# Graph attention and mean aggregation, each followed by a mixture-of-experts block

A Trainium2 kernel in raw Bass, and a series of changes to it. Each change is traced through the code, then its result is given.

The kernel runs in phases: a graph aggregation over `parts`, a top-2 expert block whose rows are scattered to `sorted_x` and gathered from `sorted_y`, and a last phase with mean aggregation and a top-1 expert block. That last phase is a software pipeline over NB row blocks: in step u the tensor engine sums the neighbours of block u into `ps_a` through `products`, while blocks u - 1, u - 2 and u - 3 are normalised, routed and sent through the second expert layer into `ps_o`. Operands such as `hp` and `xnt` hold a high and a low 16-bit part, and three products per pair restore the precision. Each engine runs its own `step` function, and counting semaphores such as `agg_ready`, `f_ready`, `hp_ready`, `o_half` and `o_read` order the shared buffers.

## The inputs

The reference program's inputs, by name, type and shape:

~~~text
x: float32 [4096, 128]
adj: int32 [4096, 4096]
L0_gnn_W: float32 [128, 128]
L0_gnn_b: float32 [128]
L0_gnn_a: float32 [128, 1]
L0_ffn_gate_w: float32 [128, 16]
L0_ffn_gate_b: float32 [16]
L0_ffn_w1: float32 [16, 128, 256]
L0_ffn_w2: float32 [16, 128, 256]
L0_ffn_w3: float32 [16, 256, 128]
L1_gnn_W: float32 [128, 128]
L1_gnn_b: float32 [128]
L1_ffn_router_w: float32 [32, 128]
L1_ffn_router_b: float32 [32]
L1_ffn_W1: float32 [32, 128, 32]
L1_ffn_b1: float32 [32, 32]
L1_ffn_W2: float32 [32, 32, 128]
L1_ffn_b2: float32 [32, 128]
~~~

## The kernel

This version passes the check below. Parts that the changes do not touch are left out, as marked.

~~~python
from contextlib import ExitStack
import concourse.bass as bass
from concourse import mybir
ALU = mybir.AluOpType
ACT = mybir.ActivationFunctionType
AX = mybir.AxisListType
F32 = mybir.dt.float32
BF16 = mybir.dt.bfloat16
F16 = mybir.dt.float16
F8 = mybir.dt.float8e4
I32 = mybir.dt.int32
U32 = mybir.dt.uint32
U8 = mybir.dt.uint8
RMAX = bass.bass_isa.ReduceOp.max
ds = bass.ds
P = 128
F8_ONE = 56
EPS = 1e-5
SHIFT = 64.0
S_X = 4096.0
S_W = 256.0
S_H = 64.0
NEVER = 2.0 ** 100
class Steps:
    def __init__(self, eng, sem, base=0):
        self.eng, self.sem, self.base, self.n = eng, sem, base, 0
    def then(self, ins):
        ins.then_inc(self.sem, 1)
        self.n += 1
    def wait(self):
        self.eng.wait_ge(self.sem, self.base + self.n)
def over(ap, shape, axis):
    return ap.unsqueeze(axis).to_broadcast(shape)
def build(nc, x, adj_t, g0_w, g0_b, g0_a, gate_w, gate_b, w1, w2, w3, g1_wt, g1_b,
          router_wt, router_b, f_w1, f_b1, f_w2, f_b2, out):
    N, D = x.shape
    NB = N // P
    E0, _, H0 = w1.shape
    E1 = router_wt.shape[1]
    H1 = f_w1.shape[1] // E1
    HC0 = H0 // P
    TOP = 2
    TILES = N * TOP // P + E0
    ROWS = TILES * P
    EH1 = E1 * H1
    KC1 = EH1 // P
    V3 = 3 * (D + 1)
    V2 = 2 * D + 1
    PART = D + 1
    sorted_x = nc.dram_tensor("sorted_x", (ROWS, D), F32).ap()
    sorted_y = nc.dram_tensor("sorted_y", (ROWS, D), F32).ap()
    with ExitStack() as whole:
        def sb(name, shape, dt, ctx=whole):
            return ctx.enter_context(nc.sbuf_tensor(name, shape, dt))
        def ps(name, shape, dt, ctx=whole):
            return ctx.enter_context(nc.psum_tensor(name, shape, dt))
        def sem(name):
            return whole.enter_context(nc.semaphore(name))
        equal_one = sb("equal_one", [P, NB, N], U8)
        xs = sb("xs", [P, NB, D], F32)
        ident = sb("ident", [P, P], F32)
        ident16 = sb("ident16", [P, P], F16)
        before = sb("before", [P, P], BF16)
        ones16 = sb("ones16", [P, P], BF16)
        stats = sb("stats", [P, NB, 6], F32)
        mean = sb("mean", [P, NB], F32)
        rstd = sb("rstd", [P, NB], F32)
        tmp = [sb(f"tmp{i}", [P, NB], F32) for i in range(4)]
        pos = sb("pos", [P, TOP, NB], U32)
        gates = sb("gates", [P, TOP, NB], F32)
        tile_w12 = sb("tile_w12", [1, TILES], I32)
        tile_w3 = sb("tile_w3", [1, TILES], I32)
        def inverse_root(dve, v, r, var, root, t):
            v.then(dve.reciprocal(t, root))
            v.wait()
            v.then(dve.tensor_tensor(t, t, var, ALU.mult))
            v.wait()
            v.then(dve.tensor_tensor(t, t, root, ALU.add))
            v.wait()
            v.then(dve.reciprocal(r, t))
            v.wait()
            v.then(dve.tensor_scalar(r, r, 2.0, None, ALU.mult))
        def row_norms(dve, v, var_ready, root_ready, arrived=None):
            Q = NB // 4
            for q in range(4):
                if arrived:
                    dve.wait_ge(arrived[q], 16)
                with dve.Fori(0, Q) as c:
                    dve.bn_stats(stats[:, ds(c + q * Q, 1), :], xs[:, ds(c + q * Q, 1), :]).then_inc(v.sem, 1)
            v.n += NB
            v.wait()
            v.then(dve.tensor_tensor(mean[:, :], stats[:, :, 1], stats[:, :, 4], ALU.add))
            v.then(dve.tensor_tensor(tmp[2][:, :], stats[:, :, 1], stats[:, :, 4], ALU.subtract))
            v.then(dve.tensor_tensor(tmp[3][:, :], stats[:, :, 2], stats[:, :, 5], ALU.add))
            v.wait()
            v.then(dve.tensor_scalar(mean[:, :], mean[:, :], 0.5, None, ALU.mult))
            v.then(dve.tensor_tensor(tmp[2][:, :], tmp[2][:, :], tmp[2][:, :], ALU.mult))
            v.wait()
            v.then(dve.scalar_tensor_tensor(out=tmp[3][:, :], in0=tmp[2][:, :], scalar=D / 4.0, in1=tmp[3][:, :],
                                            op0=ALU.mult, op1=ALU.add))
            v.wait()
            dve.tensor_scalar(tmp[0][:, :], tmp[3][:, :], 1.0 / D, EPS, ALU.mult, ALU.add).then_inc(var_ready, 1)
            dve.wait_ge(root_ready, 1)
            inverse_root(dve, v, rstd[:, :], tmp[0][:, :], tmp[1][:, :], tmp[2][:, :])
            v.wait()
        attend_ctx = ExitStack()
        parts = sb("parts", [P, NB, V3], BF16, attend_ctx)
        with ExitStack() as ctx:
            G = 4
            w_sb = sb("w_sb", [P, D], F32, ctx)
            b_bc = sb("b_bc", [P, D], F32, ctx)
            a_bc = sb("a_bc", [P, D], F32, ctx)
            zeros = sb("zeros", [P, D], F32, ctx)
            xn = sb("xn", [P, 2, G, D], F32, ctx)
            xnt = sb("xnt", [P, 2, G * P], F32, ctx)
# ... lines 116 to 132 left out
            with nc.Block() as block:
                @block.sync
                def _(sp):
                    q = NB // 4
                    for i in range(4):
                        sp.dma_start(xs[:, i * q:(i + 1) * q, :],
                                     x[i * q * P:(i + 1) * q * P, :].rearrange("(c p) d -> p c d", p=P)).then_inc(x_in[i], 16)
# ... lines 140 to 197 left out
                def _(dve):
# ... lines 199 to 203 left out
                    STEPS = 1
                    with dve.Fori(0, NB // G // 2) as i:
                        for k in range(2):
                            g = i * 2 + k
                            for c in range(G):
                                n = dve.tensor_scalar(xn[:, k, c, :], xs[:, ds(g * G + c, 1), :].rearrange("p a d -> p (a d)"),
                                                      mean[:, ds(g * G + c, 1)], rstd[:, ds(g * G + c, 1)],
                                                      ALU.subtract, ALU.mult)
                            n.then_inc(xn_ready, 1)
                            dve.wait_ge(val_copied, g + 1)
# ... lines 214 to 226 left out
                    dve.wait_ge(weight_ready, 1)
                    v.then(dve.tensor_scalar(hsum[:, :], hsum[:, :], 0.0, None, ALU.not_equal))
                    v.wait()
                    v.then(dve.tensor_tensor(values[:, :, D], values[:, :, D], hsum[:, :], ALU.mult))
# ... lines 231 to 234 left out
                    dve.wait_ge(high_ready, 2)
                    dve.tensor_tensor(values[:, :, :], values[:, :, :], parts[:, :, 0:PART], ALU.subtract).then_inc(mid_ready, 1)
                    dve.wait_ge(mid_ready, 2)
                    dve.tensor_tensor(parts[:, :, 2 * PART:V3], values[:, :, :], parts[:, :, PART:2 * PART], ALU.subtract)
        with ExitStack() as ctx:
            HALF = NB * P // 2
            NST = 3
            stage = [sb(f"stage{i}", [P, HALF], I32, ctx) for i in range(NST)]
            mask = [sb(f"mask{i}", [P, NB * P], U8, ctx) for i in range(2)]
            agg = sb("agg", [P, 2, PART], F32, ctx)
# ... lines 245 to 248 left out
            UN = 6
            NH = 2 * NB
            with nc.Block() as block:
                def load(sp, half, s, wait):
                    if wait is not None:
                        sp.wait_ge(adj_used, wait)
                    sp.dma_start(stage[s][:, :], adj_t[ds(half, 1), :, :].rearrange("a p n -> p (a n)")).then_inc(adj_in[s], 16)
                @block.sync
                def _(sp):
                    for j in range(NST):
                        load(sp, j, j % NST, None)
                    with sp.Fori(0, NH // NST - 1) as i:
                        for s in range(NST):
                            load(sp, i * NST + (s + NST), s, i * NST + (s + 1))
                    for j in range(NH // NST * NST, NH):
                        load(sp, j, j % NST, j - NST + 1)
                @block.tensor
                def _(pe):
                    with pe.Fori(0, NB // 2) as i:
                        for k in range(2):
                            b = i * 2 + k
                            pe.wait_ge(mask_ready, b * 2 + 2)
                            pe.wait_ge(agg_free, b + 1)
                            pe.ldweights(ident16[:, :], tile_position=(0, 0))
                            for c in range(NB):
                                m = pe.matmul(ps_a[:, k, 0:V3], mask[k][:, c * P:(c + 1) * P].bitcast(F8), parts[:, c, :],
                                              start=(c == 0), stop=(c == NB - 1))
                            m.then_inc(agg_ready, 1)
                @block.vector
                def _(dve):
                    dve.sem_inc(agg_free, 2)
                    def masks(half, s, k, part, in_loop_round):
                        dve.wait_ge(adj_in[s], in_loop_round)
                        m = mask[k][:, part * HALF:(part + 1) * HALF]
                        dve.tensor_scalar(m, stage[s][:, :], 0, F8_ONE, ALU.is_gt, ALU.mult).then_inc(mask_ready, 1)
                        dve.tensor_scalar(equal_one[:, :, :].rearrange("p b n -> p (b n)")[:, ds(half * HALF, HALF)],
                                          stage[s][:, :], 1, F8_ONE, ALU.is_equal, ALU.mult).then_inc(adj_used, 1)
                    def finish(b, k, n):
                        dve.wait_ge(agg_ready, b + 1)
                        dve.tensor_reduce(agg[:, k, :], ps_a[:, k, 0:V3].rearrange("p (t f) -> p f t", t=3), AX.X, ALU.add)\
                           .then_inc(agg_free, 1)
                        dve.wait_ge(agg_free, b + 3)
                        dve.tensor_scalar(inv[:, k:k + 1], agg[:, k, D:PART], 1e-30, None, ALU.max).then_inc(v_b, 1)
                        dve.wait_ge(v_b, b * 2 + 1)
                        dve.reciprocal(inv[:, k:k + 1], inv[:, k:k + 1]).then_inc(v_b, 1)
                        dve.wait_ge(v_b, b * 2 + 2)
                        row = xs[:, ds(b, 1), :].rearrange("p a d -> p (a d)")
                        dve.scalar_tensor_tensor(out=row, in0=agg[:, k, 0:D], scalar=inv[:, k:k + 1], in1=row,
                                                 op0=ALU.mult, op1=ALU.add)
                    def halves(b, base_round, h0):
                        raise NotImplementedError
                    def body(b0, rounds, nblocks, first):
                        for j in range(nblocks):
                            for part in range(2):
                                hh = 2 * j + part
                                if part == 0 and not (first and j < 2):
                                    dve.wait_ge(agg_ready, b0 + (j - 1))
                                masks(b0 * 2 + hh, hh % NST, j % 2, part, rounds + 16 * (hh // NST + 1))
                            if not (first and j == 0):
                                finish(b0 + (j - 1), (j - 1) % 2, j)
# ... lines 309 to 314 left out
                def _(pool):
                    pool.wait_ge(agg_ready, NB)
                @block.scalar
                def _(act):
                    act.wait_ge(agg_ready, NB)
        attend_ctx.close()
        with ExitStack() as ctx:
            G = 4
            TOPK_LOW = -3e38
# ... lines 324 to 354 left out
            with nc.Block() as block:
                @block.sync
                def _(sp):
                    sp.dma_start(gw[:, :], gate_w).then_inc(gate_in, 16)
                    sp.dma_start(gb[:, :], gate_b.partition_broadcast(P)).then_inc(gate_in, 16)
                @block.gpsimd
                def _(pool):
# ... lines 362 to 370 left out
                    for c in range(NB):
                        for k in range(TOP):
                            pool.indirect_dma_start(out=sorted_x, out_offset=bass.IndirectOffsetOnAxis(ap=pos[:, k, c:c + 1], axis=0),
                                                    in_=xn[:, c, :], in_offset=None).then_inc(scattered, 16)
                    pool.wait_ge(scattered, 16 * TOP * NB)
                @block.scalar
                def _(act):
                    act.wait_ge(var_ready, 1)
                    act.activation(tmp[1][:, :], tmp[0][:, :], ACT.Sqrt).then_inc(root_ready, 1)
                    with act.Fori(0, NB // G // 2) as i:
                        for k in range(2):
                            act.wait_ge(xt_ready, i * 2 + (k + 1))
                            act.activation(xnt[:, k, :], ps_t[:, k, :], ACT.Copy).then_inc(xt_copied, 1)
                    act.wait_ge(gap_ready, 1)
                    act.activation(gates[:, 1, :], tmp[0][:, :], ACT.Exp).then_inc(ratio_ready, 1)
# ... lines 386 to 405 left out
                def _(dve):
# ... lines 407 to 437 left out
                    dve.tensor_tensor(both[:, :, :].rearrange("p e b -> p b e"), hot[0][:, :, :], hot[1][:, :, :], ALU.add)\
                       .then_inc(both_ready, 1)
                    dve.tensor_tensor(tmp[0][:, :], best[1][:, :], best[0][:, :], ALU.subtract).then_inc(gap_ready, 1)
                    dve.wait_ge(ratio_ready, 1)
                    v.then(dve.tensor_scalar(tmp[1][:, :], gates[:, 1, :], 1.0, None, ALU.add))
# ... lines 443 to 467 left out
                    for k in range(TOP):
# ... lines 469 to 471 left out
                        v.wait()
                        dve.tensor_copy(pos[:, k, :], best[k][:, :]).then_inc(pos_ready, 1)
                    S = [1, TILES, E0]
                    v.then(dve.tensor_tensor(past[:, :, :], over(tile_no[:, :], S, 2), over(cum[0:1, :], S, 1), ALU.is_ge))
# ... lines 476 to 483 left out
        with ExitStack() as ctx:
            UN = 4
# ... lines 486 to 504 left out
            LAST = TILES + 3
            assert TILES % UN == 0
            def in_steps(eng, step):
                for s in range(UN):
                    step(s, s, s)
                with eng.Fori(1, TILES // UN) as i:
                    for j in range(UN):
                        step(i * UN + j, j, None)
                for s in range(TILES, LAST):
                    step(s, s % UN, s)
            def runs(s, known, lag):
                return known is None or 0 <= known - lag < TILES
# ... lines 517 to 523 left out
                    def load(s, j, known):
                        if not runs(s, known, 0):
                            return
                        if known is None:
                            sp.wait_ge(tx_ready, s - (UN - 1))
                        sp.dma_start(xt[:, j, :], sorted_x.rearrange("(t p) d -> t p d", p=P)[ds(s, 1), :, :]
                                     .rearrange("t p d -> p (t d)")).then_inc(row_in[j], 16)
                    in_steps(sp, load)
                @block.gpsimd
                def _(pool):
                    pool.wait_ge(y_copied, TILES)
# ... lines 535 to 554 left out
                    def stored_upto(s, j, known):
                        if known is not None:
                            return (known - 3) // 2 * 16
                        return (s - j) * 8 + (j - 3) // 2 * 16
# ... lines 559 to 563 left out
                    def row_round(s, j, known):
                        return (known // UN + 1) * 16 if known is not None else (s - j) * (16 // UN) + 16
# ... lines 566 to 596 left out
                    def step(s, j, known):
                        if runs(s, known, 1):
                            k = (j - 1) % 2
                            dve.wait_ge(gated, s)
                            dve.tensor_tensor(hid[:, k, :], gate_act[:, k, :], ps_h[:, k, H0:2 * H0], ALU.mult).then_inc(hid_ready, 1)
                        if runs(s, known, 2):
                            k = (j - 2) % 2
                            dve.wait_ge(ht_ready, s - 1)
                            if known is None or known - 2 >= 2:
                                dve.wait_ge(y_ready, s - 3)
                            dve.tensor_copy(hT[:, k, :], ps_ht[:, k, 0:H0]).then_inc(ht_copied, 1)
# ... lines 608 to 610 left out
        with ExitStack() as ctx:
            rows = sb("rows", [P, TOP, NB, D], F32, ctx)
            v_d, var_ready, root_ready = sem("v_d"), sem("var_ready3"), sem("root_ready3")
            gathered = [sem(f"gathered{i}") for i in range(NB)]
# ... lines 615 to 617 left out
            with nc.Block() as block:
                @block.sync
                def _(sp):
                    sp.dma_start(wb[:, :], g1_b.partition_broadcast(P)).then_inc(bias_in, 16)
                @block.gpsimd
                def _(pool):
                    for c in range(NB):
                        for k in range(TOP):
                            pool.indirect_dma_start(out=rows[:, k, c, :], out_offset=None, in_=sorted_y,
                                                    in_offset=bass.IndirectOffsetOnAxis(ap=pos[:, k, c:c + 1], axis=0))\
                                .then_inc(gathered[c], 16)
                @block.scalar
                def _(act):
                    act.wait_ge(var_ready, 1)
                    act.activation(tmp[1][:, :], tmp[0][:, :], ACT.Sqrt).then_inc(root_ready, 1)
                    Q = NB // 4
                    for q in range(4):
                        c = slice(q * Q, (q + 1) * Q)
                        act.wait_ge(xn_ready, (q + 1) * Q)
                        act.activation(parts2[:, c, 0:D], xn[:, c, :], ACT.Copy).then_inc(high_ready, 1)
                @block.vector
                def _(dve):
                    v = Steps(dve, v_d)
                    v.then(dve.memset(parts2[:, :, 2 * D:V2], 1.0))
                    for c in range(NB):
                        dve.wait_ge(gathered[c], 16 * TOP)
                        for k in range(TOP):
                            v.then(dve.scalar_tensor_tensor(out=xs[:, c, :], in0=rows[:, k, c, :], scalar=gates[:, k, c:c + 1],
                                                            in1=xs[:, c, :], op0=ALU.mult, op1=ALU.add))
                            v.wait()
                    row_norms(dve, v, var_ready, root_ready)
                    v.then(dve.tensor_scalar(rstd[:, :], rstd[:, :], S_X, None, ALU.mult))
                    v.wait()
                    base = v.n
                    Q = NB // 4
                    for q in range(4):
                        with dve.Fori(0, Q) as b:
                            dve.tensor_scalar(rows[:, 0, ds(b + q * Q, 1), :].rearrange("p a d -> p (a d)"),
                                              xs[:, ds(b + q * Q, 1), :].rearrange("p a d -> p (a d)"),
                                              mean[:, ds(b + q * Q, 1)], rstd[:, ds(b + q * Q, 1)], ALU.subtract, ALU.mult)\
                               .then_inc(xn_ready, 1)
                    dve.wait_ge(bias_in, 16)
                    dve.wait_ge(xn_ready, NB)
                    dve.tensor_tensor(xs[:, :, :], xs[:, :, :], over(wb[:, :], [P, NB, D], 1), ALU.add)
                    for q in range(4):
                        c = slice(q * Q, (q + 1) * Q)
                        dve.wait_ge(high_ready, q + 1)
                        v.then(dve.tensor_tensor(parts2[:, c, D:2 * D], xn[:, c, :], parts2[:, c, 0:D], ALU.subtract))
        with ExitStack() as ctx:
            def pair(name, rows, cols):
                return sb(name, [rows, 2, cols], F16, ctx)
            mask = sb("mask2", [P, 2, NB * P], U8, ctx)
            wide = {"wt": (P, D), "rt": (P, E1), "f1": (P, EH1), "f2": (P, KC1 * D), "b2": (E1, D)}
            source = {"wt": g1_wt, "rt": router_wt, "f1": f_w1, "f2": f_w2, "b2": f_b2}
            scales = {"wt": S_W, "rt": S_W, "f1": S_W, "f2": S_W, "b2": S_W * S_H}
            raw = {n: sb("raw_" + n, [r, c], F32, ctx) for n, (r, c) in wide.items()}
            two = {n: pair("two_" + n, r, c) for n, (r, c) in wide.items()}
            rb = sb("rb", [P, E1], F32, ctx)
            fb1 = sb("fb1", [P, KC1], F32, ctx)
            never = sb("never", [E1, KC1, P], BF16, ctx)
            falling1 = sb("falling1", [P, E1], F32, ctx)
            total = sb("total", [P, D], F32, ctx)
# ... lines 680 to 692 left out
            others_t = sb("others_t", [E1, P], BF16, ctx)
            hot_t = sb("hot_t", [E1, P], F16, ctx)
            hm = raw["f1"][:, :].rearrange("p (c n) -> p c n", c=KC1)
            hp = sb("hp", [P, 2, KC1, P], F16, ctx)
            fin = sb("fin", [P, 2, D], F32, ctx)
            ps_a = ps("ps_a2", [P, 2, 512], F32, ctx)
# ... lines 699 to 701 left out
            ps_i = ps("ps_i", [P, 4 * P], F16, ctx)
            ps_o = ps("ps_o", [P, 512], F32, ctx)
            names = "w_in const_ready mask_copied agg_ready agg_read norm_ready at_ready at_copied wx_ready var_ready root_ready " \
                    "xn_ready xt_ready xt_copied lg_ready lg_read others_ready ot_ready hot_ready f_ready relu_ready high_ready " \
                    "hp_ready o_half o_read fin_ready weight_high weights_ready scaled".split()
            (w_in, const_ready, mask_copied, agg_ready, agg_read, norm_ready, at_ready, at_copied, wx_ready, var_ready, root_ready,
             xn_ready, xt_ready, xt_copied, lg_ready, lg_read, others_ready, ot_ready, hot_ready, f_ready, relu_ready, high_ready,
             hp_ready, o_half, o_read, fin_ready, weight_high, weights_ready, scaled) = [sem("m_" + n) for n in names]
            own_e = sem("own_e")
            own = {n: sem("own_" + n) for n in "abc"}
            stored = [sem(f"stored_m{i}") for i in range(2)]
            LAST = NB + 3
            CH = KC1 // 2
            W = len(wide)
            def in_steps(eng, step):
                for u in range(4):
                    step(u, u % 2, u)
                with eng.Fori(2, NB // 2) as i:
                    for k in range(2):
                        step(i * 2 + k, k, None)
                for u in range(NB, LAST):
                    step(u, u % 2, u)
            def runs(known, lag):
                return known is None or 0 <= known - lag < NB
            def has(known, lag, before):
                return known is None or known - lag >= before
            with nc.Block() as block:
                @block.sync
# ... lines 730 to 734 left out
                    def step(u, k, known):
                        if runs(known, 3):
                            sp.wait_ge(fin_ready, u - 2)
                            sp.dma_start(out.rearrange("(b p) d -> b p d", p=P)[ds(u - 3, 1), :, :].rearrange("b p d -> p (b d)"),
                                         fin[:, 1 - k, :]).then_inc(stored[1 - k], 16)
# ... lines 740 to 757 left out
                    def step(u, k, known):
                        if runs(known, 0):
                            if has(known, 0, 2):
                                pool.wait_ge(agg_ready, u - 1)
                            pool.tensor_copy(mask[:, k, :].bitcast(F32), equal_one[:, ds(u, 1), :].rearrange("p b n -> p (b n)").bitcast(F32))\
                                .then_inc(mask_copied, 1)
                    in_steps(pool, step)
                @block.scalar
                def _(act):
                    act.wait_ge(w_in, 16 * (W + 2))
                    for n, (r, c) in wide.items():
                        act.activation(two[n][:, 0, :], raw[n][:, :], ACT.Copy, scale=scales[n]).then_inc(weight_high, 1)
                    act.activation(fb1[:, :], fb1[:, :], ACT.Copy, scale=S_H).then_inc(scaled, 1)
                    act.wait_ge(scaled, 1)
                    def step(u, k, known):
                        o = 1 - k
                        def relus(half, n):
                            act.wait_ge(f_ready, n)
                            for c in range(half * CH, (half + 1) * CH):
                                r = act.activation(hm[:, c, :], ps_f[:, half, (c - half * CH) * P:(c - half * CH + 1) * P],
                                                   ACT.Relu, bias=fb1[:, c:c + 1], scale=S_H / (S_X * S_W))
                            r.then_inc(relu_ready, 1)
                            act.wait_ge(relu_ready, n)
                            act.activation(hp[:, 0, half * CH:(half + 1) * CH, :], hm[:, half * CH:(half + 1) * CH, :], ACT.Copy)\
                               .then_inc(high_ready, 1)
                        if runs(known, 2):
                            act.wait_ge(xt_ready, u - 1)
                            act.activation(xnt[:, k, :, :], ps_i[:, 0:2 * P], ACT.Copy).then_inc(xt_copied, 1)
                        if runs(known, 1):
                            act.wait_ge(at_ready, u)
                            act.activation(aggt[:, o, :, :], ps_t[:, :, :], ACT.Copy).then_inc(at_copied, 1)
                        if runs(known, 3):
                            if has(known, 3, 1):
                                act.wait_ge(hp_ready, u * 2 - 6)
                                act.wait_ge(o_half, u * 2 - 6)
                            relus(1, u * 2 - 4)
                        if runs(known, 2):
                            act.wait_ge(ot_ready, u - 1)
                            act.activation(others_t[:, :], ps_i[0:E1, 2 * P:3 * P], ACT.Copy).then_inc(hot_ready, 1)
                            act.activation(hot_t[:, :], ps_i[0:E1, 2 * P:3 * P], ACT.Copy, bias=1.0).then_inc(hot_ready, 1)
                        if runs(known, 1):
                            act.wait_ge(var_ready, u)
                            act.activation(sq[:, 1:2], sq[:, 0:1], ACT.Sqrt).then_inc(root_ready, 1)
                        if runs(known, 2):
                            if has(known, 2, 1):
                                act.wait_ge(hp_ready, u * 2 - 5)
                                act.wait_ge(o_half, u * 2 - 5)
                            relus(0, u * 2 - 3)
                    in_steps(act, step)
                @block.tensor
                def _(pe):
                    THREE = ((0, 0), (0, 1), (1, 0))
                    def step(u, k, known):
                        o = 1 - k
                        def products(lo, hi):
                            if not runs(known, 0):
                                return
                            if lo == 0:
                                pe.wait_ge(mask_copied, u + 1)
                                if has(known, 0, 2):
                                    pe.wait_ge(agg_read, u * 2 - 2)
                            pe.ldweights(ident16[:, :], tile_position=(0, 0))
                            for c in range(lo, hi):
                                m = pe.matmul(ps_a[:, k, 0:V2], mask[:, k, c * P:(c + 1) * P].bitcast(F8), parts2[:, c, :],
                                              start=(c == 0), stop=(c == NB - 1))
                            if hi == NB:
                                m.then_inc(agg_ready, 1)
                        def second(half):
                            pe.wait_ge(hp_ready, u * 2 - 5 + half)
                            for c in range(half * CH, (half + 1) * CH):
                                for a, b in THREE:
                                    m = pe.matmul(ps_o[:, 0:D], hp[:, a, c, :], two["f2"][:, b, c * D:(c + 1) * D],
                                                  start=(c + a + b == 0), stop=False)
                            if half == 0:
                                m.then_inc(o_half, 1)
                        q = NB // 8
                        products(0, 2 * q)
                        if runs(known, 2):
                            pe.wait_ge(xn_ready, u - 1)
                            for a in range(2):
                                t = pe.transpose(ps_i[:, a * P:(a + 1) * P], xn[:, k, a, :], ident16[:, :])
                            t.then_inc(xt_ready, 1)
                        products(2 * q, 3 * q)
                        if runs(known, 1):
                            pe.wait_ge(norm_ready, u)
                            for a in range(2):
                                t = pe.transpose(ps_t[:, a, :], agg[:, o, a, :], ident16[:, :])
                            t.then_inc(at_ready, 1)
                        products(3 * q, 4 * q)
                        if runs(known, 2):
                            pe.wait_ge(xt_copied, u - 1)
                            for a, b in THREE:
                                m = pe.matmul(ps_w[:, D:D + E1], xnt[:, k, a, :], two["rt"][:, b, :], start=(a + b == 0), stop=(a == 1))
                            m.then_inc(lg_ready, 1)
                        if runs(known, 3):
                            if has(known, 3, 1):
                                pe.wait_ge(o_read, u - 3)
                            second(0)
                        if runs(known, 1):
                            pe.wait_ge(at_copied, u)
                            if runs(known, 2):
                                pe.wait_ge(lg_read, u - 1)
                            for a, b in THREE:
                                m = pe.matmul(ps_w[:, 0:D], aggt[:, o, a, :], two["wt"][:, b, :], start=(a + b == 0), stop=(a == 1))
                            m.then_inc(wx_ready, 1)
                        products(4 * q, 6 * q)
                        if runs(known, 3):
                            second(1)
                            for b in range(2):
                                m = pe.matmul(ps_o[:, 0:D], hot_t[:, :], two["b2"][:, b, :], start=False, stop=(b == 1))
                            m.then_inc(o_half, 1)
                        if runs(known, 2):
                            pe.wait_ge(others_ready, u - 1)
                            pe.transpose(ps_i[0:E1, 2 * P:3 * P], others[:, :], ident16[:, :]).then_inc(ot_ready, 1)
                        products(6 * q, 7 * q)
                        if runs(known, 2):
                            pe.wait_ge(hot_ready, u * 2 - 2)
                            if has(known, 2, 1):
                                pe.wait_ge(relu_ready, u * 2 - 4)
                            for c in range(KC1):
                                to = ps_f[:, c // CH, c % CH * P:(c % CH + 1) * P]
                                for a, b in THREE:
                                    pe.matmul(to, two["f1"][:, a, c * P:(c + 1) * P], xnt[:, k, b, :], start=(a + b == 0), stop=False)
                                m = pe.matmul(to, never[:, c, :], others_t[:, :], start=False, stop=True)
                                if c % CH == CH - 1:
                                    m.then_inc(f_ready, 1)
                        products(7 * q, 8 * q)
                    pe.wait_ge(weights_ready, W)
                    in_steps(pe, step)
                @block.vector
                def _(dve):
                    for j, n in enumerate(wide):
                        dve.wait_ge(weight_high, j + 1)
                        dve.scalar_tensor_tensor(out=two[n][:, 1, :], in0=raw[n][:, :], scalar=scales[n], in1=two[n][:, 0, :],
                                                 op0=ALU.mult, op1=ALU.subtract).then_inc(weights_ready, 1)
                    dve.wait_ge(w_in, 16 * (W + 2))
                    dve.wait_ge(const_ready, 4)
                    def step(u, k, known):
                        o = 1 - k
                        if runs(known, 1):
                            dve.wait_ge(agg_ready, u)
                            dve.reciprocal(inv[:, o:o + 1], ps_a[:, o, 2 * D:V2]).then_inc(agg_read, 1)
                            dve.tensor_reduce(total[:, :], ps_a[:, o, 0:2 * D].rearrange("p (t f) -> p f t", t=2), AX.X, ALU.add)\
                               .then_inc(agg_read, 1)
                            dve.wait_ge(agg_read, u * 2)
                            dve.tensor_scalar(agg[:, o, 0, :], total[:, :], inv[:, o:o + 1], None, ALU.mult).then_inc(own["a"], 1)
                            dve.wait_ge(own["a"], u)
                            dve.scalar_tensor_tensor(out=agg[:, o, 1, :], in0=total[:, :], scalar=inv[:, o:o + 1], in1=agg[:, o, 0, :],
                                                     op0=ALU.mult, op1=ALU.subtract).then_inc(norm_ready, 1)
                        def low_part(half):
                            c = slice(half * CH, (half + 1) * CH)
                            dve.wait_ge(high_ready, u * 2 - 5 + half)
                            dve.tensor_tensor(hp[:, 1, c, :], hm[:, c, :], hp[:, 0, c, :], ALU.subtract).then_inc(hp_ready, 1)
                        if runs(known, 3):
                            low_part(0)
                        if runs(known, 2):
                            dve.wait_ge(lg_ready, u - 1)
                            dve.scalar_tensor_tensor(out=lg[:, :], in0=ps_w[:, D:D + E1], scalar=1.0 / (S_X * S_W), in1=rb[:, :],
                                                     op0=ALU.mult, op1=ALU.add).then_inc(lg_read, 1)
                            dve.wait_ge(lg_read, u - 1)
                            dve.tensor_reduce(best1[:, :], lg[:, :], AX.X, ALU.max).then_inc(own["b"], 1)
                            dve.wait_ge(own["b"], u * 3 - 5)
                            dve.scalar_tensor_tensor(out=lg[:, :], in0=lg[:, :], scalar=best1[:, :], in1=falling1[:, :],
                                                     op0=ALU.is_ge, op1=ALU.mult).then_inc(own["b"], 1)
                            dve.wait_ge(own["b"], u * 3 - 4)
                            dve.tensor_reduce(which1[:, :], lg[:, :], AX.X, ALU.max).then_inc(own["b"], 1)
                            dve.wait_ge(own["b"], u * 3 - 3)
                            dve.tensor_scalar(others[:, :], falling1[:, :], which1[:, :], 1.0, ALU.is_equal, ALU.subtract)\
                               .then_inc(others_ready, 1)
                        if runs(known, 1):
                            row = xs[:, ds(u - 1, 1), :].rearrange("p a d -> p (a d)")
                            C = 7
# ... lines 930 to 933 left out
                            dve.wait_ge(own["c"], at(1))
                            dve.tensor_scalar(sq[:, 5:6], sq[:, 4:5], -1.0 / D, None, ALU.mult).then_inc(own["c"], 1)
                            dve.wait_ge(own["c"], at(2))
                            dve.tensor_scalar(xc[:, :], row, sq[:, 5:6], None, ALU.add).then_inc(own["c"], 1)
                            dve.wait_ge(own["c"], at(3))
                            dve.scalar_tensor_tensor(out=squares[:, :], in0=xc[:, :], scalar=1.0, in1=xc[:, :], op0=ALU.mult,
                                                     op1=ALU.mult, accum_out=sq[:, 4:5]).then_inc(own["c"], 1)
                            dve.wait_ge(own["c"], at(4))
                            dve.tensor_scalar(sq[:, 0:1], sq[:, 4:5], 1.0 / D, EPS, ALU.mult, ALU.add).then_inc(var_ready, 1)
                        if runs(known, 3):
                            low_part(1)
                        if runs(known, 1):
# ... lines 946 to 954 left out
                            dve.wait_ge(own_e, u * 2)
                            dve.tensor_tensor(xn[:, o, 1, :], xc[:, :], xn[:, o, 0, :], ALU.subtract).then_inc(xn_ready, 1)
                        if runs(known, 3):
                            dve.wait_ge(o_half, u * 2 - 4)
                            if has(known, 3, 2):
                                dve.wait_ge(stored[o], stored_upto(u, k, known))
                            dve.tensor_scalar(expert_out[:, :], ps_o[:, 0:D], 0.0, 1.0 / (S_W * S_H), ALU.max, ALU.mult).then_inc(o_read, 1)
                            dve.wait_ge(o_read, u - 2)
                            dve.tensor_tensor(fin[:, o, :], expert_out[:, :], xs[:, ds(u - 3, 1), :].rearrange("p a d -> p (a d)"), ALU.add)\
                               .then_inc(fin_ready, 1)
                    def stored_upto(u, k, known):
                        if known is not None:
                            return (known - 3) // 2 * 16
                        return (u - k) * 8 + (k - 3) // 2 * 16
                    in_steps(dve, step)
        mean_ctx.close()
def kernel(**inputs):
# ... lines 972 to 988 left out
    }
    nc = bacc.Bacc("TRN2", target_bir_lowering=False, num_devices=1)
    sent, args = {}, []
    for name, v in arrays.items():
        v = np.ascontiguousarray(v)
        sent[name] = v
        args.append(nc.dram_tensor(name, v.shape, mybir.dt.from_np(v.dtype), kind="ExternalInput").ap())
    args.append(nc.dram_tensor("out", (n, d), F32, kind="ExternalOutput").ap())
# ... lines 997 to 1000 left out
~~~

## The check

Each version is built for the chip and then run in the instruction-level simulator with its race detector on. The run must end, and the outputs must be finite and agree with the reference within bounds. A version can fail by a data race (a PSUM bank conflict among them), a semaphore race, a deadlock, NaN or inf, wrong values, a read of memory that it has not written, or a refusal by the build. The simulator fills memory that was never written with NaN and refuses most reads of bytes that still belong to an earlier tile.

## Change 1, to the kernel above

~~~diff
--- before.py
+++ after.py
@@ -823,13 +823,15 @@
                             if hi == NB:
                                 m.then_inc(agg_ready, 1)
                         def second(half):
+                            if half == 0:
+                                for b in range(2):
+                                    pe.matmul(ps_o[:, 0:D], hot_t[:, :], two["b2"][:, b, :], start=(b == 0), stop=False)
                             pe.wait_ge(hp_ready, u * 2 - 5 + half)
                             for c in range(half * CH, (half + 1) * CH):
                                 for a, b in THREE:
                                     m = pe.matmul(ps_o[:, 0:D], hp[:, a, c, :], two["f2"][:, b, c * D:(c + 1) * D],
-                                                  start=(c + a + b == 0), stop=False)
-                            if half == 0:
-                                m.then_inc(o_half, 1)
+                                                  start=False, stop=(c + a == KC1))
+                            m.then_inc(o_half, 1)
                         q = NB // 8
                         products(0, 2 * q)
                         if runs(known, 2):
@@ -860,16 +862,13 @@
                             for a, b in THREE:
                                 m = pe.matmul(ps_w[:, 0:D], aggt[:, o, a, :], two["wt"][:, b, :], start=(a + b == 0), stop=(a == 1))
                             m.then_inc(wx_ready, 1)
-                        products(4 * q, 6 * q)
-                        if runs(known, 3):
-                            second(1)
-                            for b in range(2):
-                                m = pe.matmul(ps_o[:, 0:D], hot_t[:, :], two["b2"][:, b, :], start=False, stop=(b == 1))
-                            m.then_inc(o_half, 1)
+                        products(4 * q, 5 * q)
                         if runs(known, 2):
                             pe.wait_ge(others_ready, u - 1)
                             pe.transpose(ps_i[0:E1, 2 * P:3 * P], others[:, :], ident16[:, :]).then_inc(ot_ready, 1)
-                        products(6 * q, 7 * q)
+                        products(5 * q, 7 * q)
+                        if runs(known, 3):
+                            second(1)
                         if runs(known, 2):
                             pe.wait_ge(hot_ready, u * 2 - 2)
                             if has(known, 2, 1):
~~~

The change issues the `hot_t` bias matmuls first in `second(0)`, increments `o_half` in both halves, moves `second(1)` behind the transpose of `others`, and re-splits `products`. Two things are to be checked: whether `hot_t` holds the block summed in `ps_o` throughout those bias matmuls, and whether the waits on `hp_ready`, `o_half` and `f_ready` can all be met in the new order.

The scalar engine writes `hot_t` at lag 2, after `act.wait_ge(ot_ready, u - 1)`, and the tensor engine waits for `hot_ready` `u * 2 - 2` before the `f1` matmuls of that step. In step u + 1 `second(0)` sums the same block at lag 3. The next write of `hot_t` needs the transpose of `others` queued behind `second(0)`, and the Trainium skill, "TensorE: Matmul & The Clock Gate", has matmuls finish in program order. The bias matmuls read the right block, and `start=(b == 0)` opens `ps_o` after `pe.wait_ge(o_read, u - 3)`.

In step 3 `second(1)` needs `hp_ready` 2 from `low_part(1)`, hence `relus(1, 2)`, which needs `f_ready` 2 from step 2 and stands before the scalar engine's wait on `ot_ready`. `o_half` reaches 1, then 2: `relus(0, 3)` asks for 1 and the vector read for 2. `f_ready` 3 follows `second(1)`, which needs nothing from `relus(0, 3)`, so no circle closes. The `products` bounds 0, 2, 3, 4, 5, 7, 8 times `q` leave no gap.

Verdict: it passes the check.

Result: the version passed the check.

## Change 2, to the kernel above

~~~diff
--- before.py
+++ after.py
@@ -837,7 +837,7 @@
                             for a in range(2):
                                 t = pe.transpose(ps_i[:, a * P:(a + 1) * P], xn[:, k, a, :], ident16[:, :])
                             t.then_inc(xt_ready, 1)
-                        products(2 * q, 3 * q)
+                        products(2 * q, 4 * q)
                         if runs(known, 1):
                             pe.wait_ge(norm_ready, u)
                             for a in range(2):
~~~

The change makes the `products` call before the transposes into `ps_t` end at `4 * q` instead of `3 * q`, with the other calls as they were. Two things are to be checked: whether `agg_ready` is incremented once per block after its last matmul, and whether the ranges passed to `products` in one step cover each chunk of `parts2` exactly once.

Inside `products` the increment stands under `if hi == NB`, and of the calls in one step only `products(7 * q, 8 * q)` has that bound. Its last matmul, `c == NB - 1`, raises `agg_ready` once per block, and the vector engine's `dve.wait_ge(agg_ready, u)` in the next step asks for that count. The signal is right and follows the last write to `ps_a`.

The ranges are 0 to 2q, 2q to 4q, 3q to 4q, 4q to 6q, 6q to 7q and 7q to 8q, because `products(3 * q, 4 * q)` after the `ps_t` transposes is still there. They add up to 9q matmuls for 8q chunks, with chunks 3q to 4q - 1 of `parts2` taken twice. `start` is set for `c == 0` alone, so the second pass accumulates. The ones column doubles for those chunks too, so a row with s neighbours there and t elsewhere is divided by t + 2s, and its sum counts the s rows twice. That is a mean with wrong weights, 2/9 for this eighth under an even spread. `agg`, and `out` after it, come out finite and wrong.

Verdict: it gives wrong values.

Result: the version gave wrong values.

~~~text
output 0 (4096, 128): relative error 3.329e-02 (under 2e-2 is asked for); farthest at (1864, 116): 2.474492073059082 for 3.8257932662963867
~~~

## Change 3, on top of change 1

~~~diff
--- before.py
+++ after.py
@@ -66,10 +66,23 @@
         mean = sb("mean", [P, NB], F32)
         rstd = sb("rstd", [P, NB], F32)
         tmp = [sb(f"tmp{i}", [P, NB], F32) for i in range(4)]
-        pos = sb("pos", [P, TOP, NB], U32)
+        pos = sb("pos", [P, TOP, NB], I32)
         gates = sb("gates", [P, TOP, NB], F32)
         tile_w12 = sb("tile_w12", [1, TILES], I32)
         tile_w3 = sb("tile_w3", [1, TILES], I32)
+        def norm_stats(dve, act, v, sums, roots, n, stage):
+            raise NotImplementedError
+        def moments(dve, v, st, m, var, d):
+            v.then(dve.tensor_tensor(m, st[:, :, 1], st[:, :, 4], ALU.add))
+            v.then(dve.tensor_tensor(d, st[:, :, 1], st[:, :, 4], ALU.subtract))
+            v.then(dve.tensor_tensor(var, st[:, :, 2], st[:, :, 5], ALU.add))
+            v.wait()
+            v.then(dve.tensor_scalar(m, m, 0.5, None, ALU.mult))
+            v.then(dve.tensor_tensor(d, d, d, ALU.mult))
+            v.wait()
+            v.then(dve.scalar_tensor_tensor(out=var, in0=d, scalar=D / 4.0, in1=var, op0=ALU.mult, op1=ALU.add))
+            v.wait()
+            v.then(dve.tensor_scalar(var, var, 1.0 / D, EPS, ALU.mult, ALU.add))
         def inverse_root(dve, v, r, var, root, t):
             v.then(dve.reciprocal(t, root))
             v.wait()
@@ -839,13 +852,12 @@
                             for a in range(2):
                                 t = pe.transpose(ps_i[:, a * P:(a + 1) * P], xn[:, k, a, :], ident16[:, :])
                             t.then_inc(xt_ready, 1)
-                        products(2 * q, 3 * q)
+                        products(2 * q, 4 * q)
                         if runs(known, 1):
                             pe.wait_ge(norm_ready, u)
                             for a in range(2):
                                 t = pe.transpose(ps_t[:, a, :], agg[:, o, a, :], ident16[:, :])
                             t.then_inc(at_ready, 1)
-                        products(3 * q, 4 * q)
                         if runs(known, 2):
                             pe.wait_ge(xt_copied, u - 1)
                             for a, b in THREE:
@@ -867,8 +879,6 @@
                             pe.wait_ge(others_ready, u - 1)
                             pe.transpose(ps_i[0:E1, 2 * P:3 * P], others[:, :], ident16[:, :]).then_inc(ot_ready, 1)
                         products(5 * q, 7 * q)
-                        if runs(known, 3):
-                            second(1)
                         if runs(known, 2):
                             pe.wait_ge(hot_ready, u * 2 - 2)
                             if has(known, 2, 1):
@@ -880,6 +890,8 @@
                                 m = pe.matmul(to, never[:, c, :], others_t[:, :], start=False, stop=True)
                                 if c % CH == CH - 1:
                                     m.then_inc(f_ready, 1)
+                        if runs(known, 3):
+                            second(1)
                         products(7 * q, 8 * q)
                     pe.wait_ge(weights_ready, W)
                     in_steps(pe, step)
~~~

The change declares `pos` as `I32`, adds the helpers `norm_stats` and `moments`, merges two `products` calls into one ahead of the `ps_t` transposes, and moves `second(1)` behind the `f_ready` matmuls. Two things are to be checked: whether both indirect DMAs read from `pos` the row numbers intended, and whether the waits on `hp_ready`, `relu_ready` and `o_half` form no cycle across engines.

`dve.tensor_copy(pos[:, k, :], best[k][:, :])` writes `pos`, and the scatter into `sorted_x` and the gather from `sorted_y` read `pos[:, k, c:c + 1]` as row numbers. Both tensors have `ROWS` rows, so an intended number lies between 0 and `ROWS - 1`. Such a number has the same four bytes in `I32` and `U32`, and the shape is unchanged, so both DMAs address the same rows. The two helpers are definitions without a call in the diff.

In step 4 the `f1` matmuls need `hot_ready` 6 and `relu_ready` 4. `relus(1, 4)` gives the latter from `f_ready` 4, `hp_ready` 2 and `o_half` 2, all of step 3; the former follows the transpose of `others`, queued earlier. `second(1)` then needs `hp_ready` 4 from `low_part(1)`, fed by that same `relus(1, 4)`. `relus(0, 5)` needs `o_half` 3, from `second(0)`. None of these waits needs `second(1)` of step 4. Its `o_half` 4 gates the vector read and the `relus(1, 6)` write of `hp` in step 5. The `products` bounds 0, 2, 4, 5, 7, 8 times `q` cover each chunk once.

Verdict: it passes the check.

Result: the version passed the check.
